# A change to a kernel

A Trainium2 kernel in Tile. Each change is traced through the code before it is run; then its result is given, and at the end why.

## The inputs

From the reference program:

~~~python
kernel_name = 'mk_prb_d1_jaxref_r8_3d8673'
~~~

The reference program's inputs, by name, type and shape:

~~~text
L0_attn_x: float32 [2, 1024, 256]
L0_attn_qkv_w: float32 [16, 48]
L0_attn_conv_w0: float32 [8, 1, 3, 3]
L0_attn_conv_b0: float32 [8]
L0_attn_conv_w1: float32 [8, 1, 3, 3]
L0_attn_conv_b1: float32 [8]
L0_attn_proj_w: float32 [16, 16]
L0_attn_proj_b: float32 [16]
L0_attn_ln_w: float32 [16]
L0_attn_ln_b: float32 [16]
L0_ffn_gate_weight: float32 [16, 256]
L0_ffn_e_score_correction_bias: float32 [16]
L0_ffn_gate_proj: float32 [16, 176, 256]
L0_ffn_up_proj: float32 [16, 176, 256]
L0_ffn_down_proj: float32 [16, 256, 176]
L0_ffn_shared_gate_w: float32 [352, 256]
L0_ffn_shared_up_w: float32 [352, 256]
L0_ffn_shared_down_w: float32 [256, 352]
~~~

## The kernel

This version passes the check below.

~~~python
from contextlib import ExitStack
import concourse.bass as bass
import concourse.tile as tile
from concourse import mybir
from concourse._compat import with_exitstack
from concourse.masks import make_identity
F32 = mybir.dt.float32
F16 = mybir.dt.float16
BF16 = mybir.dt.bfloat16
I32 = mybir.dt.int32
AF = mybir.ActivationFunctionType
ALU = mybir.AluOpType
AX = mybir.AxisListType
PE = mybir.EngineType.PE
DVE = mybir.EngineType.DVE
ACT = mybir.EngineType.Activation
PSUM = bass.MemoryType.PSUM
DRAM = bass.MemoryType.DRAM
P = 128
B, H, W = 2, 1024, 256
C = 16
HD = 8
WIN = 8
NW = 4
E, I = 16, 176
HI = I // 2
NG, PER = 4, 4
TOPG, TOPK = 2, 6
SCALE = 2.5
EPS = 1e-5
UNITS = E * I
NCH = 25
ROUTED = UNITS // P
NBLK = 4
TB = 512
ROWS = B * H
NTL = ROWS // P
ROW = W + E
NX = 32
EARLY = 4
KEYBITS = 13
@with_exitstack
def csw_block_moe(ctx: ExitStack, tc: tile.TileContext, x, qkv_w, conv_w0, conv_b0, conv_w1, conv_b1,
                  proj_w, proj_b, ln_w, ln_b, gate_w, e_bias, w1, w2, out):
    nc = tc.nc
    const = ctx.enter_context(tc.tile_pool(name="const", bufs=1))
    big = ctx.enter_context(tc.tile_pool(name="big", bufs=1))
    work = ctx.enter_context(tc.tile_pool(name="work", bufs=1))
    small = ctx.enter_context(tc.tile_pool(name="small", bufs=2))
    route = ctx.enter_context(tc.tile_pool(name="route", bufs=1))
    dram = ctx.enter_context(tc.tile_pool(name="dram", bufs=1, space=DRAM))
    ps_u = ctx.enter_context(tc.tile_pool(name="ps_u", bufs=3, space=PSUM))
    ps_t = ctx.enter_context(tc.tile_pool(name="ps_t", bufs=1, space=PSUM))
    ps_m = ctx.enter_context(tc.tile_pool(name="ps_m", bufs=2, space=PSUM))
    def by_hl(t):
        return t.rearrange("(p l) d -> p l d", l=16)
    x_rows = x.rearrange("b r d -> (b r) d")
    xx = big.tile([P, 16, ROW], F32, name="xx", tag="xx")
    for g in range(4):
        (nc.sync if g % 2 == 0 else nc.scalar).dma_start(out=xx[:, 4 * g : 4 * g + 4, 0:W],
                                                         in_=by_hl(x_rows)[:, 4 * g : 4 * g + 4, :])
    ident = const.tile([P, P], F32, name="ident")
    make_identity(nc, ident)
    eps = const.tile([P, 1], F32, name="eps")
    nc.vector.memset(eps, EPS)
    def table_of(function):
        t = small.tile([P, 1], F32, name="warm")
        nc.scalar.activation(t, eps, function)
    table_of(AF.Sqrt)
    gw = const.tile([P, 2, E], F32, name="gw")
    nc.sync.dma_start(out=gw, in_=gate_w.rearrange("(h p) e -> p h e", p=P))
    def spread(name, v):
        t = const.tile([P, v.shape[0]], F32, name=name)
        nc.gpsimd.dma_start(out=t, in_=v.partition_broadcast(P))
        return t
    ebias = spread("ebias", e_bias)
    def counted(name, pattern, mult, dtypes, base=0):
        n = pattern[-1][1]
        ints = small.tile([P, n], I32, name=name + "_i", tag=f"ints{n}")
        nc.gpsimd.iota(ints, pattern=pattern, base=base, channel_multiplier=mult)
        out_ = []
        for d in dtypes:
            t = const.tile([P, n], d, name=f"{name}_{len(out_)}")
            nc.vector.tensor_copy(t, ints)
            out_.append(t)
        return out_
    (row_h,) = counted("row", [[1, P]], 0, [F16])
    row_f, row_i = counted("srow", [[1, 16]], 0, [F32, F16])
    (part_no,) = counted("part", [[0, 1]], 1, [F32])
    one_f = const.tile([P, 1], F32, name="one_f")
    nc.vector.memset(one_f, 1.0)
    row_no, row_noh = counted("nat", [[1, 16]], 16, [F32, F16])
    ones = const.tile([P, P], BF16, name="ones")
    nc.vector.memset(ones, 1.0)
    again = const.tile([P, 16, 16], F32, name="again")
    nc.vector.memset(again, 1.0)
    nc.vector.memset(again[:, :, 0:1], 0.0)
    top = const.tile([P, E], I32, name="top")
    nc.vector.memset(top, 1 << (KEYBITS - 1))
    one_row = const.tile([1, P], F32, name="one_row")
    nc.vector.memset(one_row, 1.0)
    base_row = const.tile([1, 16], F32, name="base_row")
    for c in range(16):
        n = sum(P // 2 if k % 2 == 0 else P for k in range(c)) + (((16 - c) * P - 1) / 2 if c % 2 == 0 else 0)
        nc.gpsimd.memset(base_row[:, c : c + 1], n)
    less = const.tile([P, 2], BF16, name="less")
    nc.vector.memset(less[:, 0:1], -0.5)
    nc.vector.memset(less[:, 1:2], -1.0)
    w1s = big.tile([P, 2, 2, UNITS], F32, name="w1s")
    w2s = big.tile([HI, 2, E, W], F32, name="w2s")
    room = big.tile([P, 4096], F32, name="room", tag="oT")
    NS = NCH - ROUTED
    w1h = room[:, 0 : 4 * NS * P].rearrange("p (a h n) -> p a h n", a=2, h=2)
    w2h = room[:, 4 * NS * P : 4 * NS * P + NS * W].rearrange("p (m d) -> p m d", m=NS)
    hmr = room[:, 4 * NS * P + NS * W : 4 * NS * P + NS * W + 3 * TB].rearrange("p (m n) -> p m n", m=3)
    lower = room[:, 4096 - E * E :].rearrange("p (e f) -> p e f", e=E)
    nc.gpsimd.memset(lower, 1.0)
    nc.gpsimd.affine_select(out=lower, in_=lower, pattern=[[1, E], [-1, E]], compare_op=ALU.is_gt, fill=0.0,
                            base=0, channel_multiplier=0)
    w2_flat = w2.rearrange("m p d -> (m p) d")
    for m in range(NS):
        nc.sync.dma_start(out=w1h[:, :, :, P * m : P * m + P], in_=w1[ROUTED + m])
        nc.sync.dma_start(out=w2h[:, m], in_=w2[ROUTED + m])
    out_rows = out.rearrange("b r d -> (b r) d")
    nc.sync.dma_start(out=out_rows, in_=x_rows)
    for m in range(ROUTED):
        nc.sync.dma_start(out=w1s[:, :, :, P * m : P * m + P], in_=w1[m])
    for s in range(2):
        for q in range(4):
            nc.sync.dma_start(out=w2s[:, s, 4 * q : 4 * q + 4, :],
                              in_=w2_flat[0:UNITS].rearrange("(e s p) d -> s p e d", s=2, p=HI)[s, :, 4 * q : 4 * q + 4])
    lw = spread("lw", ln_w)
    lb = spread("lb", ln_b)
    pb = spread("pb", proj_b)
    qpT = const.tile([4 * C, C], F32, name="qpT")
    nc.gpsimd.dma_start(out=qpT[0 : 3 * C, :], in_=qkv_w.rearrange("i k -> k i"))
    nc.gpsimd.dma_start(out=qpT[3 * C : 4 * C, :], in_=proj_w.rearrange("i k -> k i"))
    wvT = const.tile([C, C], F32, name="wvT")
    nc.gpsimd.dma_start(out=wvT, in_=qkv_w.rearrange("i k -> k i")[2 * C : 3 * C, :])
    tp = const.tile([C, 5], F32, name="tp")
    nc.gpsimd.memset(tp, 0.0)
    taps0, taps1 = (w.rearrange("(c k) -> c k", k=9) for w in (conv_w0, conv_w1))
    nc.gpsimd.dma_start(out=tp[0:HD, 0:3], in_=taps0[:, 3:6])
    for col, k in ((1, 4), (3, 1), (4, 7)):
        nc.gpsimd.dma_start(out=tp[HD:C, col : col + 1], in_=taps1[:, k : k + 1])
    cbc = const.tile([C, 1], F32, name="cbc")
    nc.gpsimd.dma_start(out=cbc[0:HD, :], in_=conv_b0.unsqueeze(1))
    nc.gpsimd.dma_start(out=cbc[HD:C, :], in_=conv_b1.unsqueeze(1))
    band = const.tile([P, 3, 8], F32, name="band")
    nc.gpsimd.memset(band, 1.0)
    for d, shift in enumerate((0, 1, -1)):
        nc.gpsimd.affine_select(out=band[:, d, :], in_=band[:, d, :], pattern=[[-C, 8]], compare_op=ALU.is_ge,
                                fill=0.0, base=C * shift, channel_multiplier=1)
        nc.gpsimd.affine_select(out=band[:, d, :], in_=band[:, d, :], pattern=[[C, 8]], compare_op=ALU.is_ge,
                                fill=0.0, base=C - 1 - C * shift, channel_multiplier=-1)
    xw_d = dram.tile([ROWS, ROW], F32, name="xw_d")
    xnT = big.tile([P, 2, 16, P], F32, name="xnT")
    pl = ps_t.tile([P, 16, E], F32, tag="h", name="pl", padded_shape=[P, 32, E])
    def statistics(g):
        st = small.tile([P, 4, 6], F32, name="st")
        mv = small.tile([P, 4, 2], F32, name="mv")
        for l in range(4):
            nc.vector.bn_stats(out=st[:, l, :], in_=xx[:, 4 * g + l, 0:W])
        for l in range(4):
            nc.vector.bn_aggr(out=mv[:, l, :], in_=st[:, l, :])
        rs = small.tile([P, 4], F32, name="rs")
        nc.scalar.activation(rs, mv[:, :, 1], AF.Sqrt, bias=eps)
        return mv, rs
    def normalized(g, mv, rs):
        off = small.tile([P, 4], F32, name="off")
        nc.vector.reciprocal(rs, rs)
        nc.vector.scalar_tensor_tensor(off, mv[:, :, 0], -1.0, rs, op0=ALU.mult, op1=ALU.mult)
        rows = [xx[:, 4 * g + l, 0:W] for l in range(4)]
        for l in range(4):
            nc.scalar.activation(rows[l], rows[l], AF.Identity, bias=off[:, l : l + 1], scale=rs[:, l : l + 1])
        for h in range(2):
            pt = ps_m.tile([P, 4, P], F32, tag="m", name="pt")
            for l in range(4):
                nc.tensor.transpose(pt[:, l, :], rows[l][:, P * h : P * h + P], ident)
            to = xnT[:, h, 4 * g : 4 * g + 4, :]
            if h == 0:
                nc.scalar.copy(to, pt)
            else:
                nc.vector.tensor_copy(to, pt)
    def logits(g):
        plT = ps_t.tile([E, TB], F32, tag="y0", name="plT")
        for h in range(2):
            nc.tensor.matmul(plT, lhsT=gw[:, h, :], rhs=xnT[:, h, 4 * g : 4 * g + 4, :].rearrange("p l q -> p (l q)"),
                             start=(h == 0), stop=(h == 1))
        lT = work.tile([E, TB], F32, tag="xo", name="lT")
        nc.scalar.copy(lT, plT)
        for l in range(4):
            nc.tensor.transpose(pl[:, 4 * g + l, :], lT[:, P * l : P * l + P], ident[0:E, 0:E])
    def shared_steps():
        ysh = big.tile([P, 16, W], F32, name="ysh", tag="ysum")
        made, hms = {}, {}
        def products(k, m):
            pg = ps_u.tile([P, TB], F32, tag="u", name="pg")
            pu = ps_u.tile([P, TB], F32, tag="u", name="pu") if m % 2 else ps_t.tile([P, TB], F32, tag="y1", name="pu")
            for half, ps in ((0, pg), (1, pu)):
                for h in range(2):
                    nc.tensor.matmul(ps, lhsT=w1h[:, half, h, P * m : P * m + P],
                                     rhs=xnT[:, h, 4 * k : 4 * k + 4, :].rearrange("p l q -> p (l q)"), start=(h == 0),
                                     stop=(h == 1))
            made[k, m] = pg, pu
        def gated(k, m):
            pg, pu = made.pop((k, m))
            hm = hmr[:, m]
            nc.scalar.activation(hm, pg, AF.Silu)
            nc.vector.tensor_tensor(hm, hm, pu, ALU.mult)
            hms[k, m] = hm
        def down(k, c):
            py = ps_t.tile([P, W], F32, tag=("y0", "h")[c % 2], name="py", padded_shape=[P, TB])
            for m in range(3):
                nc.tensor.matmul(py, lhsT=hms[k, m][:, P * c : P * c + P], rhs=w2h[:, m], start=(m == 0), stop=(m == 2))
            nc.scalar.copy(ysh[:, 4 * k + c, :], py)
            if c == 3:
                nc.gpsimd.dma_start(out=by_hl(out_rows)[:, 4 * k : 4 * k + 4, :], in_=ysh[:, 4 * k : 4 * k + 4, :],
                                    accum_op=ALU.add)
        for k in range(NBLK):
            for m in range(2):
                yield 3.4
                products(k, m)
                if k:
                    gated(k, m)
            if k == 0:
                yield 0.1
                gated(k, 0)
                gated(k, 1)
            yield 3.4
            products(k, 2)
            gated(k, 2)
            for c in range(4):
                yield 1.3
                down(k, c)
        yield None
    share = shared_steps()
    spent = [0.0, next(share)]
    def meanwhile(until):
        while spent[1] is not None and spent[0] + spent[1] <= until:
            spent[0] += spent[1]
            spent[1] = next(share)
    held = statistics(0)
    for g in range(4):
        now, held = held, statistics(g + 1) if g < 3 else None
        normalized(g, *now)
        if g > 0:
            logits(g - 1)
        meanwhile((0, 3.4, 6.8, 6.8)[g])
    table_of(AF.Sigmoid)
    logits(3)
    full = [P, 16, E]
    tmp = work.tile([P, 8, 16, E], F32, tag="qk", name="tmp")
    sc, ch, above, level, nth, wt, t6, t7 = (tmp[:, n] for n in range(8))
    nc.scalar.activation(sc, pl, AF.Sigmoid)
    table_of(AF.Silu)
    nc.vector.tensor_tensor(ch, sc, ebias.unsqueeze(1).to_broadcast(full), ALU.add)
    meanwhile(9)
    chg = ch.rearrange("p c (g j) -> p (c g) j", j=PER)
    a0, a1, a2, a3 = (chg[:, :, j] for j in range(PER))
    tt = [t_.rearrange("p c e -> p (c e)")[:, 64 * n : 64 * n + 64] for t_ in (t6, t7) for n in range(4)]
    nc.vector.tensor_tensor(tt[0], a0, a1, ALU.max)
    nc.vector.tensor_tensor(tt[1], a0, a1, ALU.min)
    nc.vector.tensor_tensor(tt[2], a2, a3, ALU.max)
    nc.vector.tensor_tensor(tt[3], a2, a3, ALU.min)
    nc.vector.tensor_tensor(tt[4], tt[0], tt[2], ALU.max)
    nc.vector.tensor_tensor(tt[5], tt[0], tt[2], ALU.min)
    nc.vector.tensor_tensor(tt[1], tt[1], tt[3], ALU.max)
    nc.vector.tensor_tensor(tt[5], tt[5], tt[1], ALU.max)
    gs = tt[6].rearrange("p (c g) -> p c g", g=NG)
    nc.vector.tensor_tensor(gs.rearrange("p c g -> p (c g)"), tt[4], tt[5], ALU.add)
    meanwhile(12)
    gfull = [P, 16, NG, NG]
    gt = work.tile(gfull, F32, tag="v", name="gt")
    eq = work.tile(gfull, F32, tag="xo", name="eq")
    them, me = gs.unsqueeze(2).to_broadcast(gfull), gs.unsqueeze(3).to_broadcast(gfull)
    nc.vector.tensor_tensor(gt, them, me, ALU.is_gt)
    nc.vector.tensor_tensor(eq, them, me, ALU.is_equal)
    nc.vector.tensor_tensor(eq, eq, lower[:, 0:NG, 0:NG].unsqueeze(1).to_broadcast(gfull), ALU.mult)
    nc.vector.tensor_tensor(gt, gt, eq, ALU.add)
    grank = tt[7].rearrange("p (c g) -> p c g", g=NG)
    nc.vector.tensor_reduce(out=grank, in_=gt, axis=AX.X, op=ALU.add)
    nc.vector.tensor_scalar(grank, grank, float(TOPG), None, op0=ALU.is_lt)
    nc.vector.tensor_tensor(chg, chg, grank.rearrange("p c g -> p (c g)").unsqueeze(2).to_broadcast([P, 64, PER]),
                            ALU.mult)
    meanwhile(15)
    top8 = route.tile([P, 16, 8], F32, name="top8")
    for c in range(16):
        nc.vector.max(out=top8[:, c, :], in_=ch[:, c, :])
    sixth = top8[:, :, TOPK - 1 : TOPK].to_broadcast(full)
    need = route.tile([P, 16], F32, name="need")
    nc.vector.tensor_tensor(above, ch, sixth, ALU.is_gt)
    nc.vector.tensor_tensor(level, ch, sixth, ALU.is_equal)
    nc.vector.tensor_reduce(out=need, in_=above, axis=AX.X, op=ALU.add)
    nc.vector.tensor_scalar(need, need, -1.0, float(TOPK), op0=ALU.mult, op1=ALU.add)
    def scan(to, of):
        flat = [t.rearrange("p a b -> p (a b)") for t in (to, again, of)]
        nc.vector.tensor_tensor_scan(flat[0], flat[1], flat[2], 0.0, op0=ALU.mult, op1=ALU.add)
    meanwhile(19)
    scan(nth, level)
    nc.vector.tensor_tensor(nth, nth, need.unsqueeze(2).to_broadcast(full), ALU.is_le)
    nc.vector.tensor_tensor(nth, nth, level, ALU.mult)
    sel = above
    nc.vector.tensor_tensor(sel, sel, nth, ALU.add)
    meanwhile(22)
    ws = route.tile([P, 16], F32, name="ws")
    nc.vector.tensor_tensor(wt, sel, sc, ALU.mult)
    nc.vector.tensor_reduce(out=ws, in_=wt, axis=AX.X, op=ALU.add)
    nc.vector.tensor_scalar(ws, ws, 1e-20, None, op0=ALU.add)
    nc.vector.reciprocal(ws, ws)
    nc.vector.scalar_tensor_tensor(xx[:, :, W:ROW], wt, SCALE, ws.unsqueeze(2).to_broadcast(full), op0=ALU.mult,
                                   op1=ALU.mult)
    for g in range(4):
        nc.sync.dma_start(out=by_hl(xw_d)[:, 4 * g : 4 * g + 4, :], in_=xx[:, 4 * g : 4 * g + 4, :])
    meanwhile(25)
    nsel = route.tile([P, E], F32, name="nsel")
    nselb = route.tile([P, E], BF16, name="nselb")
    nc.vector.tensor_reduce(out=nsel, in_=sel.rearrange("p c e -> p e c"), axis=AX.X, op=ALU.add)
    nc.vector.tensor_copy(nselb, nsel)
    pn_ = ps_m.tile([P, E], F32, tag="m", name="pn_")
    nc.tensor.matmul(pn_, lhsT=ones, rhs=nselb, start=True, stop=True)
    count = route.tile([P, E], F32, name="count")
    nc.vector.tensor_copy(count, pn_)
    square = [P, E, E]
    them, me = count.unsqueeze(1).to_broadcast(square), count.unsqueeze(2).to_broadcast(square)
    nc.vector.tensor_tensor(t6, them, me, ALU.is_lt)
    nc.vector.tensor_tensor(t7, them, me, ALU.is_equal)
    nc.vector.tensor_tensor(t7, t7, lower, ALU.mult)
    nc.vector.tensor_tensor(t6, t6, t7, ALU.add)
    rank = route.tile([P, E], F32, name="rank")
    ranki = route.tile([P, 2, E], I32, name="ranki")
    bit = route.tile([P, E], F32, name="bit")
    nc.vector.tensor_reduce(out=rank, in_=t6, axis=AX.X, op=ALU.add)
    nc.vector.tensor_copy(ranki[:, 0], rank)
    nc.vector.tensor_tensor(ranki[:, 1], top, ranki[:, 0], ALU.logical_shift_right)
    nc.vector.tensor_copy(bit, ranki[:, 1])
    key = route.tile([P, 16], F32, name="key")
    nc.vector.tensor_tensor(t7, sel, bit.unsqueeze(1).to_broadcast(full), ALU.mult)
    nc.vector.tensor_reduce(out=key, in_=t7, axis=AX.X, op=ALU.add)
    nc.vector.scalar_tensor_tensor(key, key, float(ROWS), row_no, op0=ALU.mult, op1=ALU.add)
    kb = work.tile([P, 16, P], F32, tag="prod", name="kb")
    for q in (3, 2, 1, 0):
        pk = ps_m.tile([P, 4, P], F32, tag="m", name="pk")
        for l in range(4):
            c = 4 * q + l
            nc.tensor.transpose(pk[:, l, :], key[:, c : c + 1].to_broadcast([P, P]), ident)
        (nc.vector.tensor_copy if q % 2 else nc.scalar.copy)(kb[:, 4 * q : 4 * q + 4, :], pk)
    along = route.tile([P, 16], F32, name="along")
    down_ = ps_m.tile([P, 16], F32, tag="m", name="down_")
    nc.tensor.matmul(down_, lhsT=one_row, rhs=base_row, start=True, stop=False)
    for c in range(15, -1, -1):
        n = 16 - c
        later = kb[:, c:16, :].rearrange("p c q -> p (c q)")
        beats = work.tile([P, 16, P], BF16, tag="f1024", name="beats", bufs=3)
        to = beats[:, 0:n].rearrange("p c q -> p (c q)")
        if c % 2 == 0:
            nc.scalar.activation(to, later, AF.Sign, bias=key[:, c : c + 1], scale=-1.0, accum_out=along[:, c : c + 1])
        else:
            nc.vector.tensor_scalar(to, later, key[:, c : c + 1], None, op0=ALU.is_lt, op1=ALU.add,
                                    accum_out=along[:, c : c + 1])
        for k in range(1, n):
            nc.tensor.matmul(down_[:, c + k : c + k + 1], lhsT=beats[:, k, :], rhs=less[:, c % 2 : c % 2 + 1], start=False,
                             stop=(c == 0 and k == 15))
        meanwhile(32 + (15 - c) * 0.9)
    pos = route.tile([P, 8, 2], F32, name="pos")
    halves = [t.rearrange("p (n two) -> p n two", two=2) for t in (along, down_)]
    nc.vector.scalar_tensor_tensor(pos[:, :, 0], halves[0][:, :, 0], 0.5, halves[1][:, :, 0], op0=ALU.mult, op1=ALU.add)
    nc.vector.tensor_tensor(pos[:, :, 1], halves[0][:, :, 1], halves[1][:, :, 1], ALU.add)
    pos = pos.rearrange("p n two -> p (n two)")
    cut = route.tile([P, 3, 16], I32, name="cut")
    place = route.tile([P, 2, 16], F16, name="place")
    nc.vector.tensor_copy(cut[:, 2], pos)
    nc.vector.tensor_scalar(cut[:, 0], cut[:, 2], 7, None, op0=ALU.logical_shift_right)
    nc.vector.tensor_scalar(cut[:, 1], cut[:, 2], P - 1, None, op0=ALU.bitwise_and)
    nc.vector.tensor_copy(place, cut[:, 0:2])
    ohp = work.tile([P, 16, P], F16, tag="v", name="ohp")
    oht = work.tile([P, 2, 16, NTL], F16, tag="prod", name="oht")
    selh = route.tile([P, 16, E], F16, name="selh")
    nc.vector.tensor_copy(selh, sel)
    wide, flat = [P, 8, P], [P, 16, NTL]
    nc.vector.tensor_tensor(oht[:, 0], row_i.unsqueeze(1).to_broadcast(flat), place[:, 0].unsqueeze(2).to_broadcast(flat),
                            ALU.is_equal)
    nc.vector.tensor_tensor(oht[:, 1], oht[:, 0], row_noh.unsqueeze(2).to_broadcast(flat), ALU.mult)
    phas = ps_m.tile([NTL, E], F32, tag="m", name="phas")
    for c in range(16):
        nc.tensor.matmul(phas, lhsT=oht[:, 0, c, :], rhs=selh[:, c, :], start=(c == 0), stop=(c == 15))
    pof = ps_m.tile([P, NTL], F32, tag="m", name="pof")
    for n in range(2):
        nc.vector.tensor_tensor(ohp[:, 8 * n : 8 * n + 8], row_h.unsqueeze(1).to_broadcast(wide),
                                place[:, 1, 8 * n : 8 * n + 8].unsqueeze(2).to_broadcast(wide), ALU.is_equal)
        for c in range(8 * n, 8 * n + 8):
            nc.tensor.matmul(pof, lhsT=ohp[:, c, :], rhs=oht[:, 1, c, :], start=(c == 0), stop=(c == 15))
    of = route.tile([P, NTL], I32, name="of")
    nc.vector.tensor_copy(of, pof)
    square = [NTL, NTL, E]
    has = route.tile([NTL, E], F32, name="has")
    nth_t = route.tile([NTL, E], F32, name="nth_t")
    diag = work.tile(square, BF16, tag="hm", name="diag", bufs=3)
    first = work.tile([NTL, TOPK, E], F32, tag="hm", name="first", bufs=3)
    e6t = route.tile([NTL, TOPK], F32, name="e6t")
    diag6 = route.tile([NTL, NTL, TOPK], BF16, name="diag6")
    nc.vector.tensor_scalar(has, phas, 0.0, None, op0=ALU.is_gt)
    nc.vector.tensor_tensor_scan(nth_t, one_f[0:NTL].to_broadcast([NTL, E]), has, 0.0, op0=ALU.mult, op1=ALU.add)
    nc.vector.tensor_tensor(nth_t, nth_t, has, ALU.mult)
    per_tile = ident[0:NTL, 0:NTL].unsqueeze(2)
    nc.vector.tensor_tensor(first, nth_t.unsqueeze(1).to_broadcast([NTL, TOPK, E]),
                            row_f[0:NTL, 1 : TOPK + 1].unsqueeze(2).to_broadcast([NTL, TOPK, E]), ALU.is_equal)
    nc.vector.tensor_tensor(first, first, row_f[0:NTL].unsqueeze(1).to_broadcast([NTL, TOPK, E]), ALU.mult)
    nc.vector.tensor_reduce(out=e6t, in_=first, axis=AX.X, op=ALU.add)
    nc.vector.tensor_tensor(diag6, e6t.unsqueeze(1).to_broadcast([NTL, NTL, TOPK]),
                            per_tile.to_broadcast([NTL, NTL, TOPK]), ALU.mult)
    pe6 = ps_m.tile([1, NTL * TOPK], F32, tag="m", name="pe6")
    nc.tensor.matmul(pe6, lhsT=ones[0:NTL, 0:1], rhs=diag6.rearrange("p t k -> p (t k)"), start=True, stop=True)
    e6 = route.tile([1, NTL * TOPK], I32, name="e6")
    nc.vector.tensor_copy(e6, pe6)
    nc.vector.tensor_tensor(diag, nth_t.unsqueeze(1).to_broadcast(square), per_tile.to_broadcast(square), ALU.mult)
    pf = ps_m.tile([P, NTL, E], F32, tag="m", name="pf")
    nc.tensor.matmul(pf.rearrange("p t e -> p (t e)"), lhsT=ones[0:NTL, :], rhs=diag.rearrange("p t e -> p (t e)"),
                     start=True, stop=True)
    nth2 = nth
    nc.vector.tensor_copy(nth2, pf)
    meanwhile(54)
    NXM = NTL * (E - TOPK)
    xrow = route.tile([1, 3, NXM], I32, name="xrow")
    xflat = xrow.rearrange("p a n -> p (a n)")
    left = route.tile([1, 1], I32, name="left")
    def extras_listed():
        pair_i = work.tile([P, NTL, E], I32, tag="xd", name="pair_i", bufs=2)
        nc.gpsimd.iota(pair_i, pattern=[[E, NTL], [1, E]], base=1, channel_multiplier=0)
        pair_no, more, upto = t7, wt, above
        nc.vector.tensor_copy(pair_no, pair_i)
        nc.vector.tensor_scalar(more, nth2, float(TOPK), None, op0=ALU.is_gt)
        nc.vector.tensor_tensor_scan(upto.rearrange("p t e -> p (t e)"), one_f.to_broadcast([P, NTL * E]),
                                     more.rearrange("p t e -> p (t e)"), 0.0, op0=ALU.mult, op1=ALU.add)
        yield
        xnum = route.tile([P, 4], F32, name="xnum")
        nc.vector.tensor_scalar(xnum[:, 2:3], upto[:, NTL - 1, E - 1 : E], float(-NX), 0.0, op0=ALU.add, op1=ALU.max)
        nc.vector.tensor_copy(left, xnum[0:1, 2:3])
        nc.vector.tensor_tensor(upto, upto, more, ALU.mult)
        for q in range(2):
            nc.vector.tensor_scalar(xnum[:, 3:4], part_no, 1.0 + P * q, None, op0=ALU.add)
            nc.vector.tensor_scalar(more, upto, xnum[:, 3:4], None, op0=ALU.is_equal)
            nc.vector.tensor_tensor(more, more, pair_no, ALU.mult)
            nc.vector.tensor_reduce(out=xnum[:, q : q + 1], in_=more.rearrange("p t e -> p (t e)"), axis=AX.X, op=ALU.add)
        yield
        px = ps_m.tile([1, 2, P], F32, tag="m", name="px")
        for q in range(2):
            nc.tensor.matmul(px[:, q, :], lhsT=xnum[:, q : q + 1], rhs=ident, start=True, stop=True)
        pxf = px.rearrange("p q n -> p (q n)")[:, 0:NXM]
        nc.vector.tensor_copy(xrow[:, 0], pxf)
        nc.vector.tensor_scalar(xrow[:, 2], pxf, -1.0, 0.0, op0=ALU.add, op1=ALU.max)
        nc.vector.tensor_scalar(xrow[:, 1], xrow[:, 2], 4, None, op0=ALU.logical_shift_right)
        nc.vector.tensor_scalar(xrow[:, 2], xrow[:, 2], E - 1, None, op0=ALU.bitwise_and)
        yield
    def weights_prepared():
        qp8 = work.tile([4 * C, 8, C], F32, tag="xd", name="qp8", bufs=2)
        nc.vector.tensor_copy(qp8, qpT.unsqueeze(1).to_broadcast([4 * C, 8, C]))
        yield
        pqp = ps_m.tile([P, 4 * C], F32, tag="m", name="pqp")
        nc.tensor.transpose(pqp, qp8.rearrange("k t c -> k (t c)"), ident[0 : 4 * C, 0 : 4 * C])
        qprep = const.tile([P, 4 * C], F32, name="qprep")
        nc.vector.tensor_copy(qprep, pqp)
        yield
        qrep, prep = qprep[:, 0 : 3 * C], qprep[:, 3 * C : 4 * C]
        for s in range(3):
            nc.vector.tensor_tensor(wq[:, s], qrep[:, C * s : C * s + C].unsqueeze(1).to_broadcast([P, 8, C]),
                                    band[:, 0, :].unsqueeze(2).to_broadcast([P, 8, C]), ALU.mult)
        yield
        def centred(v):
            m = small.tile([P, 1], F32, tag="cm", name="cm")
            nc.vector.tensor_reduce(out=m, in_=v, axis=AX.X, op=ALU.add)
            nc.vector.tensor_scalar(m, m, 1.0 / C, None, op0=ALU.mult)
            nc.vector.tensor_scalar(v, v, m, None, op0=ALU.subtract)
        centred(prep)
        centred(pb)
        yield
        nc.vector.tensor_tensor(wp, prep.unsqueeze(1).to_broadcast([P, 8, C]),
                                band[:, 0, :].unsqueeze(2).to_broadcast([P, 8, C]), ALU.mult)
        rd = const.tile([C, 5, C], F32, name="rd")
        nc.vector.tensor_tensor(rd, prep[0:C, :].unsqueeze(1).to_broadcast([C, 5, C]),
                                tp.unsqueeze(2).to_broadcast([C, 5, C]), ALU.mult)
        wvr = work.tile([C, 2, 8, C], F32, tag="xd", name="wvr", bufs=2)
        nc.vector.tensor_copy(wvr[:, 0], wvT.unsqueeze(1).to_broadcast([C, 8, C]))
        nc.vector.tensor_copy(wvr[:, 1].rearrange("p t c -> p (t c)"), cbc.to_broadcast([C, P]))
        yield
        pm = ps_m.tile([P, 6, C], F32, tag="m", name="pm")
        nc.tensor.matmul(pm[:, 0:5, :].rearrange("p d c -> p (d c)"), lhsT=wvr[:, 0].rearrange("p t c -> p (t c)"),
                         rhs=rd.rearrange("p d c -> p (d c)"), start=True, stop=True)
        nc.tensor.matmul(pm[:, 5, :], lhsT=wvr[:, 1].rearrange("p t c -> p (t c)"), rhs=prep[0:C, :], start=True,
                         stop=True)
        nc.vector.tensor_tensor(pb, pb, pm[:, 5, :], ALU.add)
        mm = const.tile([P, 5, C], F32, name="mm")
        nc.vector.tensor_copy(mm, pm[:, 0:5, :])
        yield
        ppb = ps_m.tile([P, P], F32, tag="m", name="ppb")
        pb8 = work.tile([P, 8, C], F32, tag="xd", name="pb8", bufs=2)
        nc.vector.tensor_copy(pb8, pb.unsqueeze(1).to_broadcast([P, 8, C]))
        nc.tensor.transpose(ppb, pb8.rearrange("p t c -> p (t c)"), ident)
        nc.vector.tensor_copy(pbc, ppb[:, 0:1])
        yield
        part = work.tile([P, 2, 8, C], F32, tag="xd", name="part", bufs=2)
        def banded(to, tap, d):
            nc.vector.tensor_tensor(to, mm[:, tap, :].unsqueeze(1).to_broadcast([P, 8, C]),
                                    band[:, d, :].unsqueeze(2).to_broadcast([P, 8, C]), ALU.mult)
        banded(lp[:, 0], 1, 0)
        banded(part[:, 0], 0, 1)
        banded(part[:, 1], 2, 2)
        banded(lp[:, 1], 3, 0)
        banded(lp[:, 2], 4, 0)
        nc.vector.tensor_tensor(lp[:, 0], lp[:, 0], part[:, 0], ALU.add)
        nc.vector.tensor_tensor(lp[:, 0], lp[:, 0], part[:, 1], ALU.add)
        yield
    wq = const.tile([P, 3, 8, C], F32, name="wq")
    wp = const.tile([P, 8, C], F32, name="wp")
    lp = const.tile([P, 3, 8, C], F32, name="lp")
    pbc = const.tile([P, 1], F32, name="pbc")
    oT = big.tile([P, 4, 2, 4, P], F32, name="oT", tag="oT")
    def attention(b, h):
        steps = []
        qk = work.tile([P, 2, 2, 8, WIN, HD], F32, tag="qk", name=f"qk{b}{h}")
        v = work.tile([P, 2, 8, HD, WIN], F32, tag="v", name=f"v{b}{h}")
        s = work.tile([P, 16, WIN, WIN], F32, tag="f1024", name=f"s{b}{h}", bufs=3)
        o = work.tile([P, 16, WIN, HD], F32, tag="f1024", name=f"o{b}{h}", bufs=3)
        xo = work.tile([P, 8, 8, C], F32, tag="xo", name=f"xo{b}{h}")
        sums = small.tile([P, 16, WIN], F32, name=f"sums{b}{h}", tag="sums")
        rows = work.tile([P, 8, P], F32, tag="f1024", name=f"rows{b}{h}", bufs=3)
        full = [P, NW, WIN, WIN, HD]
        def gather():
            for i in range(2):
                nc.scalar.copy(rows[:, 4 * i : 4 * i + 4].rearrange("p i (w r) -> p i w r", r=4),
                               xnT[:, h, :, 64 * b : 64 * b + 64].rearrange("p (i r) (w u) -> p u i w r", r=4, u=2)[:, i])
        def project(i):
            pq = ps_m.tile([P, 3, 8, C], F32, tag="m", name="pq")
            nc.tensor.matmul(pq.rearrange("p s t c -> p (s t c)"), lhsT=rows[:, i],
                             rhs=wq.rearrange("p s t c -> p (s t c)"), start=True, stop=True)
            nc.scalar.copy(qk[:, :, 0, i], pq[:, 0:2, :, 0:HD])
            nc.scalar.copy(qk[:, :, 1, :, i], pq[:, 0:2, :, HD:C])
            nc.scalar.copy(v[:, 0, i], pq[:, 2, :, 0:HD].rearrange("p t c -> p c t"))
            nc.scalar.copy(v[:, 1, :, :, i], pq[:, 2, :, HD:C])
        held = {}
        def products(n):
            pr = work.tile([P, NW, WIN, WIN, HD], F32, tag="prod", name="pr")
            br, m = n // 8, n % 8
            q_, k_ = (qk[:, part, br, m : m + NW] for part in range(2))
            nc.vector.tensor_tensor(pr, q_.unsqueeze(3).to_broadcast(full), k_.unsqueeze(2).to_broadcast(full), ALU.mult)
            held[n] = pr
        def scores(n):
            nc.vector.tensor_reduce(out=s[:, n : n + NW], in_=held.pop(n), axis=AX.X, op=ALU.add)
        rows_s = s.rearrange("p n q k -> p (n q) k")
        def highest():
            top = small.tile([P, P], F32, tag="top", name="top")
            nc.vector.tensor_reduce(out=top, in_=rows_s, axis=AX.X, op=ALU.max)
            nc.vector.tensor_tensor(rows_s, rows_s, top.unsqueeze(2).to_broadcast([P, P, WIN]), ALU.subtract)
            nc.scalar.activation(rows_s, rows_s, AF.Exp, scale=HD**-0.5)
        def totals():
            nc.vector.tensor_reduce(out=sums.rearrange("p n q -> p (n q)"), in_=rows_s, axis=AX.X, op=ALU.add)
            nc.vector.reciprocal(sums, sums)
        def weighted(n):
            pr = work.tile([P, NW, WIN, HD, WIN], F32, tag="prod", name="pv")
            br, m = n // 8, n % 8
            nc.vector.tensor_tensor(pr, s[:, n : n + NW].unsqueeze(3).to_broadcast(full),
                                    v[:, br, m : m + NW].unsqueeze(2).to_broadcast(full), ALU.mult)
            held[n] = pr
        def values(n):
            nc.vector.tensor_reduce(out=o[:, n : n + NW], in_=held.pop(n), axis=AX.X, op=ALU.add)
        def divide():
            for br in range(2):
                to = xo[:, :, :, HD * br : HD * br + HD]
                if br:
                    to = to.rearrange("p i t c -> p t i c")
                nc.vector.tensor_tensor(to, o[:, 8 * br : 8 * br + 8],
                                        sums[:, 8 * br : 8 * br + 8, :].unsqueeze(3).to_broadcast([P, 8, WIN, HD]),
                                        ALU.mult)
        def transposed(i):
            po = ps_m.tile([P, 4, P], F32, tag="m", name="po")
            for j in range(4):
                nc.tensor.transpose(po[:, j, :], xo[:, i + j].rearrange("p t c -> p (t c)"), ident)
            to = oT.rearrange("p g h r (b w i) -> p g h b i w r", b=B, i=2)[:, :, h, b, i // 4]
            nc.scalar.copy(to, po.rearrange("p j (w r) -> p j w r", r=4))
        steps.append((512, gather))
        for i in range(8):
            steps.append((512, lambda i=i: project(i)))
        for n in range(0, 16, NW):
            steps.append((2048, lambda n=n: products(n)))
            steps.append((2048, lambda n=n: scores(n)))
        steps.append((2048, highest))
        for n in range(0, 16, NW):
            steps.append((2048, lambda n=n: weighted(n)))
            if n == 0:
                steps.append((2048, totals))
            steps.append((2048, lambda n=n: values(n)))
        steps.append((1024, divide))
        for i in (0, 4):
            steps.append((512, lambda i=i: transposed(i)))
        return steps
    def edges():
        xe = [work.tile([P, 2, 4, P], F32, tag=tag, name="xe") for tag in ("v", "xo")]
        for t in xe:
            nc.gpsimd.memset(t, 0.0)
        pairs = xnT.rearrange("p h l (q e) -> p l h q e", e=2)
        for h in range(2):
            above, below = (t[:, h].rearrange("p l (q e) -> p l q e", e=2) for t in xe)
            nc.vector.tensor_copy(above[:, :, :, 1], pairs[:, 12:16, h, :, 0])
            nc.vector.tensor_copy(below[:, :, :, 0], pairs[:, 0:4, h, :, 1])
        return xe
    def attended(g, h, xe, att):
        if h == 0:
            xr = work.tile([P, 4, W], F32, tag="f1024", name="xr", bufs=3)
            nc.sync.dma_start(out=xr, in_=by_hl(xw_d)[:, 4 * g : 4 * g + 4, 0:W])
            room_ = [work.tile([P, 2, TB], F32, tag="f1024", name=name, bufs=3) for name in ("a", "sq")]
            xrs[g] = [xr] + room_
        xr, a_, sq_ = xrs[g]
        pp = ps_m.tile([P, 4, P], F32, tag="m", name="pp")
        terms = [(lp[:, 0], xnT[:, h, 4 * g : 4 * g + 4, :]),
                 (lp[:, 1], xnT[:, h, 4 * g - 4 : 4 * g, :] if g > 0 else xe[0][:, h]),
                 (lp[:, 2], xnT[:, h, 4 * g + 4 : 4 * g + 8, :] if g < 3 else xe[1][:, h]),
                 (wp, oT[:, g, h])]
        for n, (l_, r_) in enumerate(terms):
            nc.tensor.matmul(pp.rearrange("p l q -> p (l q)"), lhsT=l_.rearrange("p t c -> p (t c)"),
                             rhs=r_.rearrange("p l q -> p (l q)"), start=(n == 0), stop=(n == len(terms) - 1))
        aT = a_[:, h].rearrange("p (l q) -> p l q", l=4)
        nc.scalar.activation(aT, pp, AF.Identity, bias=pbc)
        pa = ps_m.tile([P, 4, P], F32, tag="m", name="pa")
        for l in range(4):
            nc.tensor.transpose(pa[:, l, :], aT[:, l, :], ident)
        rows_a = pa.rearrange("p l (t c) -> p (l t) c", c=C)
        wide = [P, 32, C]
        sq, a = (t[:, h].rearrange("p (n c) -> p n c", c=C) for t in (sq_, a_))
        nc.scalar.activation(sq, rows_a, AF.Square)
        var = small.tile([P, 32], F32, tag="var", name="var")
        nc.vector.tensor_reduce(out=var, in_=sq, axis=AX.X, op=ALU.add)
        nc.scalar.activation(var, var, AF.Sqrt, bias=eps, scale=1.0 / C)
        nc.vector.reciprocal(var, var)
        nc.vector.tensor_tensor(a, rows_a, var.unsqueeze(2).to_broadcast(wide), ALU.mult)
        nc.vector.tensor_tensor(a, a, lw.unsqueeze(1).to_broadcast(wide), ALU.mult)
        nc.vector.tensor_tensor(a, a, lb.unsqueeze(1).to_broadcast(wide), ALU.add)
        for m in range(2):
            to = att[m].rearrange("p n (l d) -> p n l d", d=16)[:, :, 4 * g : 4 * g + 4, 8 * h : 8 * h + 8]
            one = a.rearrange("p (l t) c -> p c l t", t=8)[:, 8 * m : 8 * m + 8]
            two = xr.rearrange("p l (t c) -> p c l t", c=C)[:, 8 * m : 8 * m + 8, :, 8 * h : 8 * h + 8]
            nc.vector.tensor_tensor(to, one, two, ALU.add)
    xrs = {}
    xsT = big.tile([P, NTL, 2, P], F32, name="xsT", tag="xx")
    ysum = big.tile([P, NTL, W], F32, name="ysum", tag="ysum")
    nc.gpsimd.memset(ysum[:, EARLY:NTL, :], 0.0)
    wsrt = route.tile([P, 1 + NTL * E], F32, name="wsrt")
    nc.gpsimd.memset(wsrt[:, 0:1], 0.0)
    w6 = route.tile([P, NTL * TOPK], F32, name="w6")
    st_ = {}
    def sorted_tile(t):
        xg = work.tile([P, ROW], F32, tag="xg", name="xg", bufs=3)
        nc.gpsimd.indirect_dma_start(out=xg, out_offset=None, in_=xw_d[:, :],
                                     in_offset=bass.IndirectOffsetOnAxis(ap=of[:, t : t + 1], axis=0))
        px_ = ps_m.tile([P, 2, P], F32, tag="m", name="px_")
        for h in range(2):
            nc.tensor.transpose(px_[:, h, :], xg[:, P * h : P * h + P], ident)
        nc.scalar.copy(xsT[:, t], px_)
        w = wsrt[:, 1 + E * t : 1 + E * t + E]
        nc.vector.tensor_copy(w, xg[:, W:ROW])
        wf = small.tile([P, TOPK, E], F32, tag="wf", name="wf")
        nc.vector.tensor_tensor(wf, nth2[:, t].unsqueeze(1).to_broadcast([P, TOPK, E]),
                                row_f[:, 1 : TOPK + 1].unsqueeze(2).to_broadcast([P, TOPK, E]), ALU.is_equal)
        nc.vector.tensor_tensor(wf, wf, w.unsqueeze(1).to_broadcast([P, TOPK, E]), ALU.mult)
        nc.vector.tensor_reduce(out=w6[:, TOPK * t : TOPK * t + TOPK], in_=wf, axis=AX.X, op=ALU.add)
    def number(ap, engine, top_):
        return nc.values_load(ap, engines=[engine], min_val=0, max_val=top_,
                              skip_runtime_bounds_check_because="made from a count below it")
    def up(s, lhs, e, w):
        pu = ps_u.tile([P, 2, I], F32, tag="u", name="pr_u")
        for h in range(2):
            nc.tensor.matmul(pu, lhsT=lhs[:, h, :], rhs=w1s[:, :, h, bass.ds(e * I, I)], start=(h == 0), stop=(h == 1))
        sg = work.tile([P, I], F32, tag="sg", name="sg", bufs=2, padded_shape=[P, P + P])
        nc.scalar.activation(sg, pu[:, 0, :], AF.Silu)
        hm = work.tile([P, I], F32, tag="hm", name="hm", bufs=3)
        nc.vector.scalar_tensor_tensor(hm, sg, w, pu[:, 1, :], op0=ALU.mult, op1=ALU.mult)
        return hm
    def hidden(hm):
        ph = ps_t.tile([HI, 2, P], F32, tag="h", name="ph", padded_shape=[HI, 4, P])
        for s in range(2):
            nc.tensor.transpose(ph[:, s, :], hm[:, HI * s : HI * s + HI], ident)
        hT = work.tile([HI, 2, P], F32, tag="hT", name="hT", bufs=2)
        nc.scalar.copy(hT, ph)
        return hT
    def down(py, hT, e, start, stop):
        for s in range(2):
            nc.tensor.matmul(py, lhsT=hT[:, s, :], rhs=w2s[:, s].rearrange("p e d -> p (e d)")[:, bass.ds(e * W, W)],
                             start=start and s == 0, stop=stop and s == 1)
    def sum_tile(n):
        return ps_t.tile([P, W], F32, tag=f"y{n % 2}", name="pr_y", padded_shape=[P, TB])
    def picked(of_, t, name):
        to = work.tile([P, 2, P], F32, tag="xd", name=name, bufs=2)
        nc.scalar.copy(to.rearrange("p h q -> p (h q)"), of_.rearrange("p t h q -> p (t h q)")[:, bass.ds(t * W, W)])
        return to
    sums = {}
    def slots():
        def six_of(t):
            for k in range(TOPK):
                n = TOPK * t + k
                yield ("six", t, k), xsT[:, t], (lambda n=n: number(e6[0:1, n : n + 1], PE, E - 1)), w6[:, n : n + 1]
        for t in range(EARLY):
            yield from six_of(t)
        for n in range(NX):
            lhs = picked(xsT, number(xrow[0:1, 1, n : n + 1], ACT, NTL - 1), "xd")
            pair = number(xrow[0:1, 0, n : n + 1], DVE, NTL * E)
            yield ("extra", n, 0), lhs, (lambda n=n: number(xrow[0:1, 2, n : n + 1], PE, E - 1)), wsrt[:, bass.ds(pair, 1)]
        for t in range(EARLY, NTL):
            yield from six_of(t)
    def finished(what, hT, e):
        kind, n, k = what
        if kind == "six":
            if k == 0:
                sums[n] = sum_tile(n)
            down(sums[n], hT, e, k == 0, k == TOPK - 1)
            if k == TOPK - 1:
                py = sums.pop(n)
                if n < EARLY:
                    nc.scalar.copy(ysum[:, n, :], py)
                else:
                    nc.vector.tensor_tensor(ysum[:, n, :], ysum[:, n, :], py, ALU.add)
                done_tiles.append(n)
        else:
            py = sum_tile(n)
            down(py, hT, e, True, True)
            t = number(xrow[0:1, 1, n : n + 1], DVE, NTL - 1)
            to = ysum.rearrange("p t d -> p (t d)")[:, bass.ds(t * W, W)]
            nc.vector.tensor_tensor(to, to, py, ALU.add)
    done_tiles = []
    def added(t):
        nc.gpsimd.indirect_dma_start(out=out_rows,
                                     out_offset=bass.IndirectOffsetOnAxis(ap=of[:, t : t + 1], axis=0),
                                     in_=ysum[:, t, :], in_offset=None, compute_op=ALU.add)
    att = []
    def all_steps():
        for steps in (extras_listed(), weights_prepared()):
            for _ in steps:
                yield 1024, lambda: None
        yield from attention_steps()
    def attention_steps():
        for b in range(B):
            for h in range(2):
                yield from attention(b, h)
        xe = []
        yield 1024, lambda: xe.extend(edges())
        att.extend(work.tile([P, 8, W], F32, tag=tag, name="att") for tag in ("prod", "qk"))
        for g in range(4):
            for h in range(2):
                yield 3584, lambda: attended(g, h, xe, att)
    def attention_added(m, b):
        nc.gpsimd.dma_start(out=out[b, 512 * m : 512 * m + 512, :].rearrange("(c p) d -> p c d", p=64),
                            in_=att[m][64 * b : 64 * b + 64], accum_op=ALU.add)
    ALL = 4 * (16 * 2048 + 2 * 2048 + 1024 + 11 * 512) + 1024 + 8 * 3584 + 11 * 1024
    walk, walked, spread_over = all_steps(), 0, 112
    for t in range(NTL):
        sorted_tile(t)
        if t == 0:
            meanwhile(100)
    step = next(walk)
    pipe = []
    source = slots()
    nslots = NTL * TOPK + NX
    waiting = [lambda m=m, b=b: attention_added(m, b) for m in range(2) for b in range(B)]
    for i in range(nslots + 4):
        entry = next(source, None)
        if entry is not None:
            what, lhs, expert, w = entry
            e = expert()
            pipe.append([what, e, up(i, lhs, e, w)])
        else:
            pipe.append(None)
        if i >= 2 and pipe[i - 2] is not None:
            pipe[i - 2].append(hidden(pipe[i - 2][2]))
        if i >= 3 and pipe[i - 3] is not None:
            finished(pipe[i - 3][0], pipe[i - 3][3], pipe[i - 3][1])
        while step and walked * spread_over <= (i + 1) * ALL:
            step[1]()
            walked += step[0]
            step = next(walk, None)
        ready = [t for t in done_tiles if t >= EARLY or i >= EARLY * TOPK + NX + 4]
        for t in ready[:1]:
            added(t)
            done_tiles.remove(t)
        if not step and waiting and not ready:
            waiting.pop(0)()
    for t in done_tiles:
        added(t)
    for add in waiting:
        add()
    count_ = nc.values_load(left, min_val=0, max_val=NTL * (E - TOPK) - NX,
                            skip_runtime_bounds_check_because="a count of at most that")
    with tc.For_i(0, count_, 1) as n:
        at = n + NX
        t = number(xflat[0:1, bass.ds(at + NXM, 1)], ACT, NTL - 1)
        pair = number(xflat[0:1, bass.ds(at, 1)], DVE, NTL * E)
        e = number(xflat[0:1, bass.ds(at + 2 * NXM, 1)], PE, E - 1)
        hm = up(0, picked(xsT, t, "xl"), e, wsrt[:, bass.ds(pair, 1)])
        py = sum_tile(0)
        down(py, hidden(hm), e, True, True)
        ys = work.tile([P, W], F32, tag="sg", name="ys", bufs=2)
        to = small.tile([P, 1], I32, tag="to", name="to")
        nc.scalar.copy(ys, py)
        nc.scalar.copy(to, of[:, bass.ds(t, 1)])
        nc.gpsimd.indirect_dma_start(out=out_rows,
                                     out_offset=bass.IndirectOffsetOnAxis(ap=to[:, 0:1], axis=0), in_=ys,
                                     in_offset=None, compute_op=ALU.add)
def kernel(**inputs):
    import numpy as np
    import concourse.bacc as bacc
    from concourse.bass_utils import run_bass_kernel_spmd
    def given(name):
        return np.ascontiguousarray(inputs[name])
    def up_rows(routed, shared):
        w = np.concatenate([given(routed).reshape(-1, W), given(shared)], axis=0)
        w = np.concatenate([w, np.zeros((NCH * P - w.shape[0], W), w.dtype)], axis=0)
        return w.reshape(NCH, P, 2, P).transpose(0, 3, 2, 1)
    w1 = np.stack([up_rows("L0_ffn_gate_proj", "L0_ffn_shared_gate_w"),
                   up_rows("L0_ffn_up_proj", "L0_ffn_shared_up_w")], axis=2)
    w2 = np.concatenate([given("L0_ffn_down_proj").transpose(0, 2, 1).reshape(-1, W),
                         given("L0_ffn_shared_down_w").T], axis=0)
    w2 = np.concatenate([w2, np.zeros((NCH * P - w2.shape[0], W), w2.dtype)], axis=0).reshape(NCH, P, W)
    host = {
        "x": given("L0_attn_x"),
        "qkv_w": given("L0_attn_qkv_w"),
        "conv_w0": given("L0_attn_conv_w0").reshape(-1),
        "conv_b0": given("L0_attn_conv_b0"),
        "conv_w1": given("L0_attn_conv_w1").reshape(-1),
        "conv_b1": given("L0_attn_conv_b1"),
        "proj_w": given("L0_attn_proj_w"),
        "proj_b": given("L0_attn_proj_b"),
        "ln_w": given("L0_attn_ln_w"),
        "ln_b": given("L0_attn_ln_b"),
        "gate_w": given("L0_ffn_gate_weight").T,
        "e_bias": given("L0_ffn_e_score_correction_bias"),
        "w1": w1,
        "w2": w2,
    }
    nc = bacc.Bacc("TRN2", target_bir_lowering=False, num_devices=1)
    arrays, args = {}, []
    for name, a in host.items():
        a = np.ascontiguousarray(a)
        arrays[f"in_{name}_dram"] = a
        args.append(nc.dram_tensor(f"in_{name}_dram", a.shape, mybir.dt.from_np(a.dtype), kind="ExternalInput").ap())
    args.append(nc.dram_tensor("out_dram", (B, H, W), F32, kind="ExternalOutput").ap())
    with tile.TileContext(nc) as tc:
        csw_block_moe(tc, *args)
    r = run_bass_kernel_spmd(nc, [arrays], core_ids=[0])
    return r.results[0]["out_dram"]
~~~

## The check

Each version is built for the chip and then run in the instruction-level simulator with its race detector on. The run must end, and the outputs must be finite and agree with the reference within bounds. A version can fail by a data race, a semaphore race, a deadlock, NaN or inf, wrong values, a read of memory that it has not written, or a refusal by the build. The simulator fills memory that was never written with NaN and refuses most reads of bytes that still belong to an earlier tile. Tile gives a tile its slot at its first write; tiles of one tag take their slots in the order in which the code first writes them, while other ready work may be reordered; a deadlock over slots is found when the kernel is built.

## Change 1, to the kernel above

~~~diff
--- before.py
+++ after.py
@@ -59,14 +59,25 @@
     for g in range(4):
         (nc.sync if g % 2 == 0 else nc.scalar).dma_start(out=xx[:, 4 * g : 4 * g + 4, 0:W],
                                                          in_=by_hl(x_rows)[:, 4 * g : 4 * g + 4, :])
+    def numbers(name, pattern, mult):
+        n = pattern[-1][1]
+        ints = const.tile([P, n], I32, name=name)
+        nc.gpsimd.iota(ints, pattern=pattern, base=0, channel_multiplier=mult)
+        return ints
+    row_ints = numbers("row_ints", [[1, P]], 0)
+    nat_ints = numbers("nat_ints", [[1, 16]], 16)
+    def cast(ints, dtype, name):
+        t = const.tile(list(ints.shape), dtype, name=name)
+        nc.vector.tensor_copy(t, ints)
+        return t
     ident = const.tile([P, P], F32, name="ident")
     make_identity(nc, ident)
     eps = const.tile([P, 1], F32, name="eps")
     nc.vector.memset(eps, EPS)
-    def table_of(function):
+    def table_of(function, behind):
         t = small.tile([P, 1], F32, name="warm")
-        nc.scalar.activation(t, eps, function)
-    table_of(AF.Sqrt)
+        nc.scalar.activation(t, behind, function)
+    table_of(AF.Sqrt, eps)
     gw = const.tile([P, 2, E], F32, name="gw")
     nc.sync.dma_start(out=gw, in_=gate_w.rearrange("(h p) e -> p h e", p=P))
     def spread(name, v):
@@ -74,22 +85,8 @@
         nc.gpsimd.dma_start(out=t, in_=v.partition_broadcast(P))
         return t
     ebias = spread("ebias", e_bias)
-    def counted(name, pattern, mult, dtypes, base=0):
-        n = pattern[-1][1]
-        ints = small.tile([P, n], I32, name=name + "_i", tag=f"ints{n}")
-        nc.gpsimd.iota(ints, pattern=pattern, base=base, channel_multiplier=mult)
-        out_ = []
-        for d in dtypes:
-            t = const.tile([P, n], d, name=f"{name}_{len(out_)}")
-            nc.vector.tensor_copy(t, ints)
-            out_.append(t)
-        return out_
-    (row_h,) = counted("row", [[1, P]], 0, [F16])
-    row_f, row_i = counted("srow", [[1, 16]], 0, [F32, F16])
-    (part_no,) = counted("part", [[0, 1]], 1, [F32])
     one_f = const.tile([P, 1], F32, name="one_f")
     nc.vector.memset(one_f, 1.0)
-    row_no, row_noh = counted("nat", [[1, 16]], 16, [F32, F16])
     ones = const.tile([P, P], BF16, name="ones")
     nc.vector.memset(ones, 1.0)
     again = const.tile([P, 16, 16], F32, name="again")
@@ -247,13 +244,19 @@
         if g > 0:
             logits(g - 1)
         meanwhile((0, 3.4, 6.8, 6.8)[g])
-    table_of(AF.Sigmoid)
+    table_of(AF.Sigmoid, xnT[:, 0, 15, P - 1 : P])
     logits(3)
+    row_h = cast(row_ints, F16, "row_h")
+    row_f = cast(row_ints[:, 0:16], F32, "row_f")
+    row_i = row_h[:, 0:16]
+    row_no, row_noh = cast(nat_ints, F32, "row_no"), cast(nat_ints, F16, "row_noh")
+    part_no = const.tile([P, 1], F32, name="part_no")
+    nc.vector.tensor_scalar(part_no, row_no[:, 0:1], 1.0 / 16, None, op0=ALU.mult)
     full = [P, 16, E]
     tmp = work.tile([P, 8, 16, E], F32, tag="qk", name="tmp")
     sc, ch, above, level, nth, wt, t6, t7 = (tmp[:, n] for n in range(8))
     nc.scalar.activation(sc, pl, AF.Sigmoid)
-    table_of(AF.Silu)
+    table_of(AF.Silu, sc[:, 0, 0:1])
     nc.vector.tensor_tensor(ch, sc, ebias.unsqueeze(1).to_broadcast(full), ALU.add)
     meanwhile(9)
     chg = ch.rearrange("p c (g j) -> p (c g) j", j=PER)
@@ -750,16 +753,19 @@
                             in_=att[m][64 * b : 64 * b + 64], accum_op=ALU.add)
     ALL = 4 * (16 * 2048 + 2 * 2048 + 1024 + 11 * 512) + 1024 + 8 * 3584 + 11 * 1024
     walk, walked, spread_over = all_steps(), 0, 112
-    for t in range(NTL):
-        sorted_tile(t)
-        if t == 0:
-            meanwhile(100)
+    sorted_tile(0)
+    meanwhile(100)
+    sorted_tile(1)
+    tiles_sorted = 2
     step = next(walk)
     pipe = []
     source = slots()
     nslots = NTL * TOPK + NX
     waiting = [lambda m=m, b=b: attention_added(m, b) for m in range(2) for b in range(B)]
     for i in range(nslots + 4):
+        while tiles_sorted < NTL and 2 * (tiles_sorted - 2) <= 3 * (i - 1):
+            sorted_tile(tiles_sorted)
+            tiles_sorted += 1
         entry = next(source, None)
         if entry is not None:
             what, lhs, expert, w = entry
~~~

### Trace

1. The diff, in order.
   - Hunk 1 adds `row_ints` [128,128] and `nat_ints` [128,16] in `const` as I32, plus a `cast` helper. `table_of` gains an input `behind`.
   - Hunk 2 removes `counted` with its `small` tags `ints128`, `ints16`, `ints1`.
   - Hunk 3 makes the Sigmoid warm-up read `xnT[:, 0, 15, P-1:P]`, builds `row_h`, `row_f`, `row_i`, `row_no`, `row_noh`, `part_no` after `logits(3)`, and makes the Silu warm-up read `sc[:, 0, 0:1]`.
   - Hunk 4 moves `sorted_tile(2..15)` into the slot loop. It touches tags `xg` (3 slots), `m` (2 PSUM slots), `wf` (2 slots), and `xsT`, `wsrt`, `w6`, `nth2`.

2. Constants. `row_ints` holds 0..127 in every partition, so `row_h` is 0..127 in F16 (exact) and `row_h[:, 0:16]` equals the old `row_i` in value and dtype. `nat_ints[p, j] = 16p + j`, at most 2047, exact in F16. `part_no` is `row_no[:, 0:1] / 16` = 16p/16 = p, exact. Readers of these names (`key`, `oht`, `ohp`, `first`, `wf`, `extras_listed`) all come later than the casts. Nothing between the old place and the new one uses them. The values hold.

3. Space. `const` gains 512 + 64 bytes of ints and loses the separate 32-byte `row_i`. `small` loses 2 × (512 + 64 + 32) bytes. There is no growth.

4. Warm-ups. `xnT[:, 0, 15, 127]` is h = 0, l = 15, written by `nc.scalar.copy(to, pt)` in `normalized(3)` before the read. `sc[:, 0, 0:1]` is written by the Sigmoid just before. Both are [128,1] SBUF inputs of ScalarE and `warm` has no reader, so only the table order is affected. Closed.

5. When does each `sorted_tile(t)` come in the trace? The condition is `2 * (tiles_sorted - 2) <= 3 * (i - 1)`.
   - i=0: 0 <= -3 is false. i=1: 0 <= 0 admits tile 2. i=2: limit 3, tile 3.
   - i=5: limit 12, up to tile 8. i=6: limit 15, up to tile 9.
   - i=7: limit 18, tiles 10 and 11. i=8: limit 21, tile 12. i=9: limit 24, tiles 13 and 14. i=10: limit 27, tile 15.

   Is each tile there before its slot? Tile 2 is first used at i=12, and tile 4 at i=56. The extras start at i=24 and may pick any tile; all 16 are sorted by i=10. So `xsT`, `wsrt` and `w6` are written before they are read. That suspicion closes.

6. `sorted_tile` also reads `nth2[:, t]`. `nth2 = nth`, and `nth` is a view `tmp[:, 4]` of `tmp`, whose tag is `qk` in `work` with bufs=1. The next tile of that tag is `qk00` of `attention(0, 0)`, first written by `nc.scalar.copy(qk[:, :, 0, i], ...)` in `project(0)`. Formerly all 16 sorted tiles preceded `step = next(walk)`. Does `project(0)` now come before the last read of `nth2`?

7. The walk by numbers. ALL = 4 × (32768 + 4096 + 1024 + 5632) + 1024 + 28672 + 11264 = 174080 + 40960 = 215040. Divided by 112 this is 1920, so steps run while `walked <= 1920 * (i + 1)`.
   - `extras_listed` yields 3 times and `weights_prepared` 8 times: 11 steps of 1024 = 11264.
   - i=5: limit 11520. `gather` runs at walked = 11264, which becomes 11776.
   - i=6: limit 13440. `project(0)` at 11776, `project(1)` at 12288, `project(2)` at 12800, `project(3)` at 13312.
   - i=7: limit 15360, `project(4)` to `project(7)`.

   So the first write of `qk00` is traced at i=6, while tiles 10 to 15, traced at i=7 to 10, still read `tmp`.

8. The slot of `qk00` is free only once every accessor of `tmp` is done, the `wf` comparisons of tiles 10..15 included. Could the scheduler simply take those comparisons earlier? They read `nth2` and `row_f` and do not themselves depend on `qk00`. Other ready work may be reordered, so the late read alone is not yet a cycle; the slots they need decide.

9. PSUM tag `m`, bufs=2. The code order of first writes is px_(9), then pq(0), pq(1), pq(2), pq(3) at i=6, then px_(10) at i=7. pq(0) is released only after its copies into `qk` and `v`, and the first of them needs the `qk` slot. With pq(0) and pq(1) both held, pq(2) has no slot, and px_(10), behind it in tag order, has none either. So the transposes reading xg(10) cannot run until `tmp` is released.

10. Tag `xg`, bufs=3. xg(7), xg(8), xg(9) can be freed, since px_(7..9) precede pq(0). So xg(10), xg(11), xg(12) are gathered. xg(13) needs the slot of xg(10), which is held until its transposes into px_(10) run. xg(13) is therefore blocked.

11. Tag `wf`, bufs=2. wf(10), wf(11), wf(12) can complete: the `w` copy needs only its `xg`, not `px_`. wf(13) can do its comparison on `nth2`, but its multiply needs `w` from `nc.vector.tensor_copy(w, xg[:, W:ROW])` of xg(13), which is blocked. wf(14) can take wf(12)'s slot and do its comparison. wf(15) needs wf(13)'s slot, which cannot be freed, so the comparison of tile 15 reading `nth2` never runs.

12. The cycle closes. `qk00` waits for the release of `tmp`; `tmp` waits for the read of `nth2[:, 15]`; that waits for wf(13); wf(13) waits for xg(13); xg(13) waits for xg(10); xg(10) waits for px_(10); px_(10) waits for pq(0); pq(0) waits for `qk00`. Reordering cannot break it, because every link is a slot, the code order of first writes within a tag, or a data dependency.

13. The remaining shared storage. `extras_listed` writes `t7`, `wt` and `above`, not `nth`, so the interleaved reads keep their values. `xsT` (tag `xx`) and `ysum` keep their order against earlier tiles. No other fault appears.

14. Weighing. The constants and warm-ups are sound, and the sorted data reaches its slots in time. The moved reads of `nth2` come after the first write of the next owner of the single `qk` slot, and the two-slot `m`, three-slot `xg` and two-slot `wf` rings turn that into a closed chain on every schedule. Old bytes cannot be read first, since the slot is not handed over. The forecast is a deadlock over slots, found when the kernel is built.

Verdict before the run: it deadlocks (chance of passing: 4 in 100).

### Result

The version deadlocked.

~~~text
DeadlockException: Deadlock detected!
Tile xg_1342 (needed by I-1345, InstDMACopy from kernel.py::655) is waiting for a slot of tag 'xg' (without tag= or offset=, a tile's tag is its name) of pool 'work' (bufs=3); all of that tag's slots are held by xg_1242, xg_1255, xg_1309.
Tile qk00_1179 (needed by I-1220, InstTensorCopy from kernel.py::539) is waiting for a slot of tag 'qk' of pool 'work' (bufs=1); all of that tag's slots are held by tmp_392.
Tile pq_1230 (needed by I-1231, InstMatmult from kernel.py::537) is waiting for a slot of tag 'm' of pool 'ps_m' (bufs=2); all of that tag's slots are held by pq_1218, pq_1224.
Tile wf_1396 (needed by I-1397, InstTensorTensor from kernel.py::664) is waiting for a slot of tag 'wf' (without tag= or offset=, a tile's tag is its name) of pool 'small' (bufs=2); all of that tag's slots are held by wf_1351, wf_1364.
If the tiles on a line above must be live at the same time, raise bufs= for their tag or give some of them another tag.
  line 849, in kernel: with tile.TileContext(nc) as tc:
~~~

## Trying a fix

Step 12 of the trace found this cycle. In the message, `qk00_1179` waits for `tmp_392`, `pq_1230` for `pq_1218` and `pq_1224`, `xg_1342` (tile 13) for three held gathers, and `wf_1396` (tile 15) for `wf_1351` and `wf_1364`. One cure is to let `nth2` live outside `tmp`.

~~~diff
--- before.py
+++ after.py
@@ -421,5 +421,5 @@
     nc.tensor.matmul(pf.rearrange("p t e -> p (t e)"), lhsT=ones[0:NTL, :], rhs=diag.rearrange("p t e -> p (t e)"),
                      start=True, stop=True)
-    nth2 = nth
+    nth2 = again
     nc.vector.tensor_copy(nth2, pf)
     meanwhile(54)
~~~

`again` is a [P, 16, 16] F32 tile of `const`, read only by the single `scan` call, before the copy from `pf`, so its storage is free afterwards and no byte is added. The last readers of `tmp` are then in `extras_listed`, traced before `project(0)`, and `qk00` can get its slot. The copy waits for the scan by tracked dependency. What remains is a fault that the build error hid, in the interleaved rings or at run time. Chance of passing: 88 in 100.

The patched version passed the check.

The run confirms that a home for `nth2` outside `tmp` breaks the cycle, and that the copy into `again` passes; the patched version was not run on a chip. The patch cures the fault and keeps the interleaved sorting. It gives up no overlap, since `pf` already depends on the scan through `sel`, but `again` no longer holds its mask. A new `route` tile for `nth2` is another place to mend.

## Why change 1 failed

The check's own text supplies the deciding rule: tiles of one tag are first written in code order. With it goes the fact that a slot frees only when every accessor of its tile is done. Before the change, `for t in range(NTL)` put all sixteen `sorted_tile` reads of `nth2` ahead of the walk, so `tmp` could end before `project(0)` needed its slot.

On a chip. The build stops while the instructions are being ordered, so no program exists and nothing reaches a chip.

The trace in hindsight. The forecast was right. The deciding steps 6, 7 and 9 to 12 hold, and the recount agrees: 215040 / 112 = 1920, a limit of 13440 at i=6, and tiles 10 and 11 at i=7. The message also settles step 8's doubt: moving the comparisons earlier did not rescue the schedule, since a `wf` tile itself found no slot. The patched version, in which only the storage of `nth2` differs, passed, so the late reads of `tmp` were the link that mattered.

To carry over. When calls are moved later into an interleaved loop, list every view they still read, find the next owner of that view's slot, and check whether the moved calls' own tiles queue, in any tag, behind tiles that cannot be released before that owner gets its slot.
